# A change to a kernel

A Trainium2 kernel in raw Bass. Each change is traced through the code before it is run; then its result is given, and at the end why.

## The kernel

This version passes the check below. Parts that the changes do not touch are left out, as marked.

~~~python
import concourse.bass as bass
from concourse import mybir
from contextlib import ExitStack
F32 = mybir.dt.float32
I32 = mybir.dt.int32
BF16 = mybir.dt.bfloat16
F16 = mybir.dt.float16
ALU = mybir.AluOpType
ACT = mybir.ActivationFunctionType
AXX = mybir.AxisListType.X
ds = bass.ds
SP = mybir.EngineType.SP
# ... lines 13 to 15 left out
def build(nc, x, src, dst, W1, b1, W2, b2, ln1_g, ln1_b, ln2_g, ln2_b, ei_w1, ei_b1, ei_w2, ei_b2,
          eu_w1, eu_b1, eu_w2, eu_b2, lne_g, lne_b, ew_w, ew_b, L1_W, L1_b, out):
    P = 128
    N, D = x.shape
    E = src.shape[0]
    NT = -(-N // P)
    NPAD = NT * P
    FULL = N // NT
    REST = N - FULL * NT
    SUB = 4
    GE = SUB * P
    U = 4
# ... lines 28 to 33 left out
    NALL = NPAD + WIN
    SW = 32
    SMAXR = N // SW + 1
    HP = P // 2
    HT = NPAD // HP
    CW = 11
    CGE = 2 * P
    CG = 26
    CB = -(-E // (CGE * CG))
    CMAXR = N // CW + 1
    CT = 25
    CELLS = NT * CW
    CN = CG * CW
    QG = G * GE // CGE
    assert SUB * SW == P and STEPS % 4 == 1 and SUB * HT <= 512
    assert CB * CG <= QG and CB % 2 == 1 and CG % 2 == 0 and CGE <= 256
    ED = ei_w2.shape[0]
    WE = ED + WIN
    TRI = 3 * WIN
# ... lines 53 to 58 stand in the diff
    ctx = ExitStack()
    with ctx:
        sb = lambda n, s, d=F32: ctx.enter_context(nc.sbuf_tensor(n, s, d))
        sem = lambda n: ctx.enter_context(nc.semaphore(n))
        dram = lambda n, s, d=F32: nc.dram_tensor(n, s, d, kind="Internal").ap()
        rel_d = dram("rel_d", (EPAD,))
        span_d = dram("span_d", (G,), I32)
        base_d = dram("base_d", (G,), I32)
        deg_d = dram("deg_d", (2, NPAD))
        srcp_d = dram("srcp_d", (EPAD,), BF16)
        kept_d = dram("kept_d", (G, P, SUB * D))
        cbase_d = dram("cbase_d", (QG,), I32)
        cspan_d = dram("cspan_d", (QG,), I32)
        cell_d = dram("cell_d", (P, K))
        x_d = dram("x_d", (NPAD, D))
        tab_p = dram("tab_p", (NPAD, ED + D))
# ... lines 75 to 80 stand in the diff
        area = counts_sb[:, NT * D:2 * NT * D]
        counts = counts_sb[:, :].bitcast(BF16).rearrange("p (b t n) -> p b t n", b=2, t=NT)
        big = area[:, :].rearrange("p (t d) -> p t d", d=D)
        rows_first = counts_sb[:, 0:2 * U * SUB * (ED + D)].rearrange("p (s u j f) -> p s u j f", s=2, u=U, j=SUB)
        rows_again = counts_sb[:, 0:2 * U * SUB * (PR + D)].rearrange("p (s u j f) -> p s u j f", s=2, u=U, j=SUB)
        assert 2 * U * SUB * (ED + D) <= NT * D and 2 * U * SUB * (PR + D) <= 2 * NT * D and WE <= P
        rows_kept = area[:, 0:2 * U * SUB * D].rearrange("p (s u e) -> p s u e", s=2, u=U)
        o1 = 2 * U * SUB * D
        hotp = area[:, o1:o1 + 2 * GE].bitcast(BF16).rearrange("p (s e) -> p s e", s=4)
        o2 = o1 + 2 * GE
        srcp_row = area[:, o2:o2 + 2 * GE].bitcast(BF16).rearrange("p (s e) -> p s e", s=4)
        assert o2 + 2 * GE <= NT * D
        spare = 2 * NT * D
        sw_ids = counts_sb[:, spare:spare + U * SUB * SW // 2].bitcast(F16).rearrange("p (w c) -> p w c", w=SW)
        spare += U * SUB * SW // 2
        dinv_h3 = counts_sb[:, spare:spare + 3 * HT // 2].bitcast(BF16).rearrange("p (k t) -> p k t", k=3)
        spare += 3 * HT // 2
        dinv_h = counts_sb[:, spare:spare + HT]
        rest_h = counts_sb[:, spare + HT:spare + 3 * HT].rearrange("p (k t) -> p k t", k=2)
# ... lines 100 to 110 left out
        o6 = GE
        win_hit = pieces[:, o6:o6 + U * SUB * SW // 2].bitcast(BF16).rearrange("p (w c) -> p w c", w=SW)
        o6 += U * SUB * SW // 2
        rel_h = pieces[:, o6:o6 + K // 2].bitcast(F16)
        o6 += K // 2
        hotw = pieces[:, o6:o6 + 2 * U * SUB * SW].rearrange("p (s w c) -> p s w c", s=2, w=SW)
        o6 += 2 * U * SUB * SW
        parts = pieces[:, o6:o6 + 2 * U * D].rearrange("p (s f) -> p s f", s=2)
        o6 += 2 * U * D
        folded = pieces[:, o6:o6 + 2 * U * SW].rearrange("p (s w) -> p s w", s=2)
        o6 += 2 * U * SW
        junk = pieces[:, o6:o6 + U * SUB * HT].rearrange("p (j t) -> p j t", j=U * SUB)
        o6 += U * SUB * HT
        o5 = 0
        rel_rows = pieces[:, o5:o5 + 2 * U * GE].rearrange("p (s u e) -> p s u e", s=2, u=U)
        o5 += 2 * U * GE
        rel_row = rel_rows[0:TRI, :, :, :]
        srct = sb("srct", [P, K])
# ... lines 129 to 135 stand in the diff
        ew = sb("ew", [P, K])
        rawz = sb("rawz", [P, K])
        tmpb = sb("tmpb", [P, K])
        idx = sb("idx", [P, 4, U * SUB], I32)
        o_idx = 3 * NT * D // 2 - K
        idx_all = pieces[:, o_idx:o_idx + K].bitcast(I32)
        o9 = 3 * NT * D // 2
        hotd = pieces[:, o9:o9 + U * SUB * WIN].rearrange("p (w c) -> p w c", w=WIN)
        o9 += U * SUB * WIN
        hot = pieces[:, o9:o9 + U * SUB * WIN // 2].bitcast(BF16).rearrange("p (w c) -> p w c", w=WIN)
        o9 += U * SUB * WIN // 2
        win = tmpb[:, 0:2 * U * D].rearrange("p (s u f) -> p s u f", s=2, u=U)
        win3 = tmpb[0:TRI, 2 * U * D:2 * U * D + U * ED].bitcast(BF16).rearrange("p (s u f) -> p s u f", s=2, u=U)
        wu = sb("wu", [ED, D])
        wts = sb("wts", [P, U * SUB])
        ones_col = sb("ones_col", [P, 1])
        ones_half = sb("ones_half", [P, 1], BF16)
        st16 = sb("st16", [P, U * SUB, 6])
# ... lines 154 to 187 left out
        dinv = sb("dinv", [P, NT])
# ... lines 189 to 225 left out
        s_dve = sem("dve_step")
        s_act = sem("act_step")
        s_pe = sem("pe_step")
        s_idx = sem("idx_copied")
# ... lines 230 to 243 left out
        s_keep = [[sem(f"rows_kept{s}_{u}") for u in range(U)] for s in range(2)]
# ... lines 245 to 248 left out
        s_w = sem("weight_times_dinv")
# ... lines 250 to 258 left out
        s_pads = sem("pads_set")
# ... lines 260 to 274 left out
        s_turned = sem("turned_copied")
        s_proj = sem("tiles_projected")
        s_tab = sem("table_tiles_ready")
        s_col = sem("index_tiles_turned")
        s_cols = sem("index_columns_copied")
        s_aggr = sem("aggregates_multiplied")
        s_aggs = sem("aggregates_scaled")
        s_gelu = sem("gelu_done")
        s_aff = sem("rows_shifted")
        s_tab2 = sem("second_tiles_ready")
        s_xb = sem("x_shifted")
        s_cast = sem("first_piece_made")
        s_cast2 = sem("second_piece_made")
        s_rest = sem("rest_made")
        s_split = sem("third_piece_made")
        s_code = sem("codes_made")
        s_upper = sem("upper_half_marked")
        s_stats2 = sem("x_statistics")
        s_var2 = sem("x_variance")
# ... lines 294 to 299 stand in the diff
                    s_relu, s_u, s_urelu, s_z, s_zcp, s_sum, s_acc, s_stage, s_sig, s_sqrt, s_kept,
                    *sum(s_keep, []), s_sq, s_oh, s_look, s_pick, s_w, s_hit, s_built, s_count, s_prod, s_staged, s_fold, s_pads, s_dsts, s_srcs, *s_x,
                    s_weights, s_consts, s_bias, s_rel, s_relq, s_srcq, s_span, s_stats, s_var, s_scaled, s_norm, s_turn,
# ... lines 303 to 309 stand in the diff
            nc.gpsimd.sem_clear(range(all_sems[0].num, all_sems[0].num + len(all_sems)))
            nc.all_engine_barrier()
        def chain(eng, sm):
            n = [0]
            def link(ins):
                n[0] += 1
                ins.then_inc(sm, 1)
                eng.wait_ge(sm, n[0])
            return link
        GROW = U * GE
        FILL = 4
        SLOTS = U * SUB
        NF = SLOTS // FILL
        QS = GROW // CGE
        TB = GE // P
        CHUNKS = [(c * TB, min(TB, NT - c * TB)) for c in range(-(-NT // TB))]
        NC = len(CHUNKS)
        PIECES = [(0, 3 * TB), (3 * TB, 6 * TB), (6 * TB, 9 * TB), (9 * TB, NT)]
        piece_of = lambda t: min(t // (3 * TB), 3)
# ... lines 329 to 354 left out
        span_row = ew[0:1, 0:G].bitcast(I32)
# ... lines 356 to 360 left out
        rstd, shift0 = dinv, cinv
# ... lines 362 to 376 left out
        with nc.Block() as block:
            @block.gpsimd
            def _(pool):
                nc.gpsimd.memset(gdst_i[96:GP, E - EFULL:GROW], N).then_inc(s_pads, 1)
                pool.wait_ge(s_pads, 1)
                nc.gpsimd.memset(gsrc_i[96:GP, E - EFULL:GROW], 0).then_inc(s_pads, 1)
                pool.wait_ge(s_pads, 2)
                nc.gpsimd.memset(x_sb[96:P, REST:NT, :], 0.0).then_inc(s_pads, 1)
                pool.wait_ge(s_pads, 3)
                nc.gpsimd.memset(acc[:, NPAD:NALL], 0.0)
                nc.gpsimd.memset(stage[:, :, :], 0.0).then_inc(s_pads, 1)
# ... lines 388 to 397 left out
                def three_parts(c):
# ... lines 399 to 403 left out
                    if c >= 2:
                        pool.wait_ge(s_parted[c % 2], 16 * (c // 2))
                    nc.gpsimd.tensor_copy(to[0], q).then_inc(s_part, 1)
                    pool.wait_ge(s_part, 4 * c + 1)
                    nc.gpsimd.tensor_tensor(rest, q, to[0], ALU.subtract).then_inc(s_part, 1)
                    pool.wait_ge(s_part, 4 * c + 2)
                    nc.gpsimd.tensor_copy(to[1], rest).then_inc(s_part, 1)
                    pool.wait_ge(s_part, 4 * c + 3)
                    nc.gpsimd.tensor_tensor(to[2], rest, to[1], ALU.subtract).then_inc(s_part, 1)
# ... lines 413 to 415 left out
            def _(sp):
                sp.wait_ge(s_pads, 3)
# ... lines 418 to 429 left out
                sp.wait_ge(s_pads, 4)
                sp.dma_start(tab_q[NPAD:NALL, :, :], zeros[:, 0:3 * ED // 2].bitcast(BF16).rearrange("p (k f) -> p k f", k=3)
                             ).then_inc(s_store, 16)
                sp.dma_start(tab_s[NPAD:NALL, :], zeros[:, 0:D]).then_inc(s_store, 16)
# ... lines 434 to 444 left out
                for k, (a, b) in enumerate(PIECES):
# ... lines 446 to 449 left out
                    for c in range(0 if k == 0 else LAST_OF[k - 1], LAST_OF[k]):
                        c0, n = CHUNKS[c]
                        sp.wait_ge(s_part, 4 * c + 4)
                        sp.dma_start(tab_q[0:NPAD, :, :].rearrange("(p t) k f -> p t k f", t=NT)[:, c0:c0 + n, :, :],
                                     q_parts[:, c % 2, 0:n, :, :]).then_inc(s_parted[c % 2], 16)
# ... lines 455 to 458 left out
                sp.wait_ge(s_parted[0], 16 * ((NC + 1) // 2))
                sp.wait_ge(s_parted[1], 16 * (NC // 2))
                sp.wait_ge(s_store, 16 * (4 + 1 + 8 + 2))
            @block.scalar
            def _(act):
# ... lines 464 to 504 left out
                for f in range(0, 4 * NF):
                    dest = (idx_all, srct, rel, cell_cols)[f // NF]
# ... lines 507 to 521 left out
            def _(pe):
# ... lines 523 to 557 left out
                pe.wait_ge(s_dve, 2)
                nc.tensor.transpose(pd[0][0:ED, 0:ED], eiw[:, :], ident[0:ED, 0:ED])
                nc.tensor.transpose(pd[0][0:ED, 256:256 + P], wv[:, 0:ED], ident[:, :]).then_inc(s_t, 1)
                pe.wait_ge(s_dve, 3)
# ... lines 562 to 571 left out
            def _(dve):
# ... lines 573 to 582 left out
                nc.vector.tensor_scalar(neg_p[0:HP, :], iota_c[0:HP, :], float(ED), -1.0, ALU.add, ALU.mult)
                nc.vector.tensor_scalar(neg_p[HP:P, :], iota_c[HP:P, :], float(ED - HP), -1.0, ALU.add, ALU.mult)
                nc.vector.tensor_reduce(fold, ident[:, :].rearrange("p (j w) -> p w j", w=SW), axis=AXX, op=ALU.add)
                nc.vector.tensor_copy(iota_row0[:, :], iota_i[:, :])
                nc.vector.tensor_copy(iota_col0[:, :], iota_c[:, :])
                nc.vector.tensor_scalar(iota_third0[:, :], iota_c[:, :], float(ED - 1), 1.0 / 3.0, ALU.add, ALU.mult
# ... lines 589 to 595 left out
                rel_link(nc.vector.tensor_reduce(gmin, v, axis=AXX, op=ALU.min))
                rel_link(nc.vector.tensor_reduce(gmax, v, axis=AXX, op=ALU.max))
# ... lines 598 to 604 left out
                def statistics(k):
# ... lines 606 to 614 left out
                    var_link(nc.vector.scalar_tensor_tensor(gap[:, a:b], gap[:, a:b], 0.25, gap[:, a:b],
                                                            ALU.mult, ALU.mult))
                    var_link(nc.vector.tensor_tensor(var[:, a:b], ve, vo, ALU.add))
                    var_link(nc.vector.scalar_tensor_tensor(var[:, a:b], var[:, a:b], 1.0 / D, gap[:, a:b],
                                                            ALU.mult, ALU.add))
                def scales(k):
# ... lines 621 to 623 left out
                    scale_link(nc.vector.scalar_tensor_tensor(shift0[:, a:b], mean[:, a:b], -0.5, rstd[:, a:b],
                                                              ALU.mult, ALU.mult))
# ... lines 626 to 639 left out
                src_link(nc.vector.tensor_scalar(gq, gsrc, 1.0 / HT, None, ALU.mult))
# ... lines 641 to 649 left out
                src_link(nc.vector.scalar_tensor_tensor(gt, gq, -float(HT), gsrc, ALU.mult, ALU.add))
# ... lines 651 to 653 left out
                src_link(nc.vector.scalar_tensor_tensor(gt, gneg, float(HT), gt, ALU.mult, ALU.add))
# ... lines 655 to 659 left out
                relq_link(nc.vector.tensor_reduce(cmin, relc, axis=AXX, op=ALU.min))
                biased(7)
                relq_link(nc.vector.tensor_reduce(cmax, relc, axis=AXX, op=ALU.max))
# ... lines 663 to 676 left out
                nc.vector.tensor_tensor(eib2[:, 1:2], eib2[:, 0:1], eub2[:, :], ALU.add).then_inc(s_dve, 1)
                nc.vector.tensor_tensor(lvec[:, 3:4], lvec[:, 0:1], lvec[:, 2:3], ALU.mult).then_inc(s_dve, 1)
                dve.wait_ge(s_dve, 2)
                nc.vector.tensor_copy(prod[:, 0:1], lvec[:, 3:4])
                nc.vector.tensor_scalar(wwb[:, :], ones[:, :], lvec[:, 2:3], None, ALU.mult)
                nc.vector.tensor_scalar(ewT[:, ED:P], ones[:, 0:P - ED], eib2[:, 0:1], None, ALU.mult)
                nc.vector.tensor_scalar(ezT[:, ED:P], ones[:, 0:P - ED], eib2[:, 1:2], None, ALU.mult)
                nc.vector.tensor_tensor(prod[:, 1:2], lvec[:, 1:2], lvec[:, 2:3], ALU.mult)
# ... lines 685 to 687 left out
                nc.vector.tensor_copy(euwT[:, :], pd[0][0:ED, 256:256 + P]).then_inc(s_dve, 1)
# ... lines 689 to 696 left out
                nc.vector.tensor_scalar(hsgw[:, :], pd[1][:, 140:141], 0.5, None, ALU.mult)
# ... lines 698 to 700 left out
                link(nc.vector.tensor_reduce(rounds_sb[:, 0:1], span_row, axis=AXX, op=ALU.max))
                link(nc.vector.tensor_scalar(rounds_sb[:, 1:2], rounds_sb[:, 0:1], 5, None, ALU.arith_shift_right))
                link(nc.vector.tensor_scalar(rounds_sb[:, 2:3], rounds_sb[:, 1:2], 1, None, ALU.add))
                link(nc.vector.tensor_reduce(rounds_sb[:, 4:5], base_sb[:, :], axis=AXX, op=ALU.max))
                top = neg_top[0:1, 0:1]
                link(nc.vector.tensor_copy(top, rounds_sb[:, 4:5]))
                link(nc.vector.tensor_scalar(top, top, -float(CW // 2), 1.0 / CW, ALU.add, ALU.mult))
# ... lines 708 to 713 left out
        def reset_windows(clear_weights=False, clear_rows=0):
            with nc.Block() as block:
# ... lines 716 to 720 left out
                def _(dve):
# ... lines 722 to 725 left out
                    if clear_weights:
                        nc.vector.memset(ew[:, :], 0.0)
# ... lines 728 to 730 left out
        def next_windows(dve, link):
# ... lines 732 to 734 left out
            link(nc.vector.tensor_scalar(base_sb[:, 0:G], base_sb[:, 0:G], WIN, NPAD, ALU.add, ALU.min))
        def keep_rows(sp, rows, it, par, k, u, keep):
            sp.wait_ge(s_gat[par][u], 16 * SUB * (k + 1))
            sp.dma_start(kept_d[ds(it * U + u, 1), :, :].rearrange("o p (j d) -> (o p) j d", d=D),
                         rows[:, par, u, :, keep:keep + D]).then_inc(s_keep[par][u], 16)
        def gather_rows(pool, rows, table, width, free):
            def indices_of_two(it, k, half, first, n=2):
                if not first:
# ... lines 743 to 745 left out
                    pool.nop(nofuse=True)
                nc.gpsimd.tensor_copy(idx[:, 2 * half:2 * half + n, :].rearrange("p s c -> p (s c)"),
                                      idx_all[:, ds(it * U * SUB, n * U * SUB)]).then_inc(s_idx, 1)
                pool.wait_ge(s_idx, k + 1)
                pool.nop(nofuse=True)
            def step(it, par, k, half, first):
                for u in range(U):
                    if not first:
                        pool.wait_ge(free, done((it - 2) * U + u))
                        pool.nop(nofuse=True)
                        pool.wait_ge(s_keep[par][u], 16 * k)
                        pool.nop(nofuse=True)
                    for j in range(SUB):
                        pool.indirect_dma_start(
                            out=rows[:, par, u, j, 0:width], out_offset=None, in_=table,
                            in_offset=bass.IndirectOffsetOnAxis(ap=idx[:, 2 * half + par, u * SUB + j:u * SUB + j + 1], axis=0)
# ... lines 762 to 775 left out
        def bases_of(eng, it):
            return nc.values_load_multi_w_load_instructions(
                base_sb[0:1, ds(it * U, U)], engines=(eng,), min_val=0, max_val=NALL - WIN)[1]
        def edge_round(update):
# ... lines 780 to 785 left out
            with nc.Block() as block:
                @block.sync
                def _(sp):
# ... lines 789 to 800 left out
                    for u in range(U):
                        sp.wait_ge(s_keep[0][u], 16 * (STEPS // 2 + 1))
                        sp.wait_ge(s_keep[1][u], 16 * (STEPS // 2))
# ... lines 804 to 807 left out
                def _(dve):
# ... lines 809 to 818 left out
                    def take_z(it, par, u):
# ... lines 820 to 826 left out
                        else:
# ... lines 828 to 833 left out
                            nc.vector.scalar_tensor_tensor(te[:, u % 2, :, :].rearrange("p j f -> p (j f)"),
                                                           te[:, u % 2, :, :].rearrange("p j f -> p (j f)"), 0.0,
                                                           wl4[:, :, :].rearrange("p j f -> p (j f)"),
                                                           ALU.max, ALU.mult).then_inc(s_relu, 1)
                            dve.wait_ge(s_relu, done(i))
                            dve.wait_ge(s_sig, done(it - 1))
                            nc.vector.tensor_reduce(zl16[:, u * SUB:(u + 1) * SUB], te[:, u % 2, :, :],
                                                    axis=AXX, op=ALU.add).then_inc(s_zcp, 1)
                    def link(it, k, ins):
                        ins.then_inc(s_dve, 1)
                        dve.wait_ge(s_dve, it * LINKS + k)
                    def variance(it):
# ... lines 846 to 848 left out
                        link(it, 2, nc.vector.scalar_tensor_tensor(t16[:, :], t16[:, :], 0.25, t16[:, :],
                                                                   ALU.mult, ALU.mult))
                        link(it, 3, nc.vector.tensor_tensor(v16[:, :], ve, vo, ALU.add))
                        link(it, 4, nc.vector.scalar_tensor_tensor(v16[:, :], v16[:, :], 1.0 / ED, t16[:, :],
                                                                   ALU.mult, ALU.add))
                        link(it, 5, nc.vector.tensor_tensor(t16[:, :], me, mo, ALU.add))
                        dve.wait_ge(s_sig, done(it - 1))
                        link(it, 6, nc.vector.scalar_tensor_tensor(zl16[:, :], t16[:, :], hsgw[:, 0:1], zw16[:, :],
                                                                   ALU.mult, ALU.subtract))
                    def scale(it):
                        dve.wait_ge(s_sqrt, it + 1)
                        link(it, 7, nc.vector.reciprocal(v16[:, :], v16[:, :]))
                        link(it, 8, nc.vector.tensor_tensor(zl16[:, :], zl16[:, :], v16[:, :], ALU.mult))
                    def hot_of(it):
                        dve.wait_ge(s_sum, done(it - 1))
                        nc.vector.tensor_tensor(
                            hot[:, :, :], iota_row[:, :].unsqueeze(2).broadcast_to([P, WIN, U * SUB]),
                            rel[:, ds(it * U * SUB, U * SUB)].unsqueeze(1).broadcast_to([P, WIN, U * SUB]),
                            ALU.is_equal).then_inc(s_hot, 1)
                    def weigh_hot(it):
                        dve.wait_ge(s_sig, done(it))
                        dve.wait_ge(s_hot, done(it))
                        nc.vector.tensor_tensor(hotd[:, :, :], hot[:, :, :],
                                                wts[:, :].unsqueeze(1).broadcast_to([P, WIN, U * SUB]),
                                                ALU.mult).then_inc(s_hotd, 1)
                    def keep_weights(it):
                        dve.wait_ge(s_sig, done(it))
                        nc.vector.tensor_copy(rawz[:, ds(it * U * SUB, U * SUB)], wts[:, :]).then_inc(s_kept, 1)
                    def add(it, u, first):
# ... lines 878 to 880 left out
                        a = acc[0:1, ds(first, WIN)]
                        last = nc.vector.tensor_tensor(a, a, pd[0][0:1, u * WIN:(u + 1) * WIN], ALU.add)
                        if not update:
                            a = acc[WIN:WIN + 1, ds(first, WIN)]
# ... lines 885 to 933 left out
                def _(pe):
                    def t_of(it, par, k, u):
# ... lines 936 to 938 left out
                        pe.nop(nofuse=True)
# ... lines 940 to 949 left out
                        pe.nop(nofuse=True)
# ... lines 951 to 983 left out
                    def q_of(it, par, k, u):
# ... lines 985 to 988 left out
                        pe.nop(nofuse=True)
# ... lines 990 to 1022 left out
                def _(act):
                    for s_ in (s_sig,) + ((s_relu, s_urelu) if update else (s_hotT, s_sq)):
                        act.sem_inc(s_, CREDIT)
                    def windows_of(it, par, u, firsts):
                        i = it * U + u
                        act.dma_start(rel_row[:, par, u, :],
                                      rel_d[ds(i * GE, GE)].rearrange("(o e) -> o e", o=1)
                                      .broadcast_to([TRI, GE])).then_inc(s_win[par][u], 16)
                        act.dma_start(win3[:, par, u, :], tab_q[ds(firsts[u], WIN), :, :].rearrange("w k f -> (w k) f")
                                      ).then_inc(s_win[par][u], 16)
                        if update:
                            act.dma_start(win[ED:WE, par, u, :], tab_s[ds(firsts[u], WIN), :]).then_inc(s_win[par][u], 16)
# ... lines 1035 to 1038 left out
                    def hotT_by_distance(it, par, k, u, firsts=None):
# ... lines 1040 to 1049 left out
                        if firsts is not None:
                            windows_of(it + 1, 1 - par, u, firsts)
                    def root_of(it):
                        act.wait_ge(s_dve, it * LINKS + 4)
                        nc.scalar.activation(v16[:, :], v16[:, :], ACT.Sqrt, bias=eps_ln[:, 0:1]).then_inc(s_sqrt, 1)
                    def weights_of(it):
                        if update:
                            act.wait_ge(s_dve, it * LINKS + 8)
# ... lines 1058 to 1072 left out
                    def step(it, par, k, first, left=3):
                        if not update and left > 1:
                            firsts = bases_of(ACTE, it + 1)
                        if not update and left > 2:
                            next_firsts = bases_of(ACTE, it + 2)
                        if update and left > 2:
                            firsts = bases_of(ACTE, it + 2)
                        for u in range(U):
                            if not update and u + 2 < U:
                                hotT_by_distance(it, par, k, u + 2, firsts if left > 1 else None)
                            elif not update and left > 1:
                                hotT_by_distance(it + 1, 1 - par, k + par, u + 2 - U, next_firsts if left > 2 else None)
                            if update:
                                relus(it, u)
                            if update and left > 2:
# ... lines 1088 to 1109 left out
            end_stage()
            with nc.Block() as block:
                @block.vector
                def _(dve):
                    link = chain(dve, s_dve)
                    link(nc.vector.tensor_scalar(tmpb[:, :], rel[:, :], iota_row[:, 0:1], None, ALU.is_ge))
                    link(nc.vector.scalar_tensor_tensor(tmpb[:, :], rel[:, :], iota_row[:, WIN - 1:WIN], tmpb[:, :],
                                                        ALU.is_le, ALU.mult))
                    link(nc.vector.tensor_tensor(tmpb[:, :], tmpb[:, :], rawz[:, :], ALU.mult))
                    link(nc.vector.tensor_tensor(ew[:, :], ew[:, :], tmpb[:, :], ALU.add))
                    next_windows(dve, link)
            end_stage()
        def sum_kept_round(x_again=False):
            looked = [pt[0], pt[1], pu[0], pu[1]]
            parts_bank, fold_bank = pz, pd
            NS = U * SUB
            PAIRS = U // 2
            SUMS = 2 * U * SUB
            def sums_to(i):
# ... lines 1129 to 1134 stand in the diff
                    step(2 * q + 1, 1, q, 1, STEPS)
                    step(2 * q + 2, 0, q + 1, 1, STEPS)
                step(STEPS - 2, 1, (STEPS - 3) // 2, 1, 2)
                step(STEPS - 1, 0, (STEPS - 1) // 2, 1, 1)
            with nc.Block() as block:
                @block.sync
                def _(sp):
                    def load(it, par):
                        for q in range(PAIRS):
                            sp.wait_ge(s_sq, done(it * PAIRS + q - 2 * PAIRS))
                            for h in range(2):
                                sp.dma_start(srcp_row[h * HP:(h + 1) * HP, par * PAIRS + q, :],
                                             srcp_d[ds((it * U + 2 * q + h) * GE, GE)].rearrange("(o e) -> o e", o=1)
                                             .broadcast_to([HP, GE])).then_inc(s_win[par][q], 16)
                        for u in range(U):
                            i = it * U + u
                            sp.wait_ge(s_sum, sums_to(i - 2 * U))
                            sp.dma_start(rows_kept[:, par, u, :], kept_d[ds(i, 1), :, :].rearrange("o p f -> (o p) f")
                                         ).then_inc(s_gat[par][u], 16)
                    def step(it, par, k, before, left):
                        if left > 1:
                            load(it + 1, 1 - par)
                    load(0, 0)
                    if x_again:
                        sp.wait_ge(s_pads, 1)
# ... lines 1160 to 1164 left out
                def _(act):
# ... lines 1166 to 1188 left out
                    def step(it, par, k, before, left):
                        if before:
                            stage_parts(it - 1, 1 - par)
                        if left > 2:
                            one_hots(it + 2, par, k + 1)
                        if before:
                            stage_folded(it - 1, 1 - par)
                    one_hots(0, 0, 0)
                    one_hots(1, 1, 0)
                    two_by_two(act, step)
                    stage_parts(STEPS - 1, 0)
                    stage_folded(STEPS - 1, 0)
                @block.tensor
                def _(pe):
                    pe.sem_inc(s_sum, SUMS)
                    pe.sem_inc(s_look, 3 * CREDIT)
                    pe.sem_inc(s_fold, CREDIT)
                    def look(it, par):
                        for q in range(PAIRS):
                            n = it * PAIRS + q
                            pe.wait_ge(s_oh, done(n))
                            pe.wait_ge(s_pick, done(it * U + 2 * q + 1 - U))
                            v = hotp[:, par * PAIRS + q, :].rearrange("n (j p) -> n j p", j=SUB)
# ... lines 1212 to 1222 stand in the diff
                        pe.wait_ge(s_stage, done(it - 2))
                        for u in range(U):
                            pe.wait_ge(s_gat[par][u], 16 * (k + 1))
                            for j in range(SUB):
                                nc.tensor.matmul(parts_bank[par][j * SW:(j + 1) * SW, u * D:(u + 1) * D],
                                                 hotw[:, par, :, u * SUB + j],
                                                 rows_kept[:, par, u, j * D:(j + 1) * D],
                                                 start=True, stop=True).then_inc(s_sum, 1)
                    def fold_windows(it, par):
                        pe.wait_ge(s_stage, done(it))
                        pe.wait_ge(s_staged, done(it - 2))
                        for u in range(U):
                            mm = nc.tensor.matmul(fold_bank[par][:, u * SW:(u + 1) * SW], parts[:, par, u * D:(u + 1) * D],
                                                  fold, start=True, stop=True)
                        mm.then_inc(s_fold, 1)
                    def step(it, par, k, before, left):
                        if left > 1:
                            look(it + 1, 1 - par)
                        sums(it, par, k)
                        if before:
                            fold_windows(it - 1, 1 - par)
                    look(0, 0)
                    two_by_two(pe, step)
                    fold_windows(STEPS - 1, 0)
                @block.vector
                def _(dve):
                    link = chain(dve, s_dve)
                    for s_ in (s_hot, s_pick, s_w, s_hit):
                        dve.sem_inc(s_, CREDIT)
                    link(nc.vector.tensor_scalar(rel_h, rel[:, :], s_off[:, 0:1], 2.0 * SW, ALU.subtract, ALU.min))
                    def window_hits(it):
                        dve.wait_ge(s_hot, done(it - 1))
# ... lines 1255 to 1273 stand in the diff
                        dve.wait_ge(s_sum, sums_to((it - 2) * U + U - 1))
                        nc.vector.tensor_tensor(hotw[:, par, :, :], win_hit,
                                                wr[:, :].unsqueeze(1).broadcast_to([P, SW, NS]),
                                                ALU.mult).then_inc(s_hot, 1)
# ... lines 1278 to 1293 stand in the diff
                            i = it * U + u
                            a = acc[:, ds(firsts[u], SW)]
                            pool.wait_ge(s_acc, done(i - 1 + U))
                            nc.gpsimd.tensor_tensor(a, a, folded[:, par, u * SW:(u + 1) * SW],
                                                    ALU.add).then_inc(s_acc, 1)
                    two_by_two(pool, step)
            end_stage()
            with nc.Block() as block:
                @block.vector
                def _(dve):
                    nc.vector.tensor_scalar(s_off[:, :], s_off[:, :], float(SW), None, ALU.add)
                    nc.vector.tensor_scalar(base_sb[:, 0:G], base_sb[:, 0:G], SW, NPAD, ALU.add, ALU.min)
            end_stage()
        def count_round():
            built = [[pt[0], pt[1]], [pu[0], pu[1]]]
            halves = ((0, CT), (CT, NT))
            code = tmpb
            with nc.Block() as block:
                @block.vector
                def _(dve):
                    link = chain(dve, s_dve)
                    dve.sem_inc(s_hit, CREDIT)
                    link(nc.vector.tensor_scalar(rawz[:, :], rel[:, :], 0.0, None, ALU.is_ge))
                    link(nc.vector.scalar_tensor_tensor(rawz[:, :], rel[:, :], float(CW - 1), rawz[:, :],
                                                        ALU.is_le, ALU.mult))
                    link(nc.vector.tensor_tensor(code[:, :], srct[:, :], rel[:, :], ALU.add))
                    link(nc.vector.tensor_tensor(code[:, :], code[:, :], rawz[:, :], ALU.mult))
                    with dve.Fori(0, CB) as b:
                        for g in range(CG):
                            i = b * CG + g
                            dve.wait_ge(s_built, done(i - 2))
                            for j in range(2):
                                nc.vector.tensor_scalar(hit_p[:, g % 2, j, :], part_ids[:, :],
                                                        ew[:, ds(i * 2 + j, 1)], None, ALU.is_equal)
                                last = nc.vector.tensor_scalar(hit_c[:, g % 2, j, :], cell_ids[:, :],
                                                               code[:, ds(i * 2 + j, 1)], None, ALU.is_equal)
# ... lines 1330 to 1395 left out
                def _(pool):
                    pool.sem_inc(s_acc, CREDIT + CG)
                    def batch(b, par):
                        pool.wait_ge(s_staged, done(b))
                        for g0 in range(0, CG, U):
                            n = min(U, CG - g0)
                            firsts = nc.values_load_multi_w_load_instructions(
                                base_sb[0:1, ds(b * CG + g0, n)], engines=(POOL,), min_val=0, max_val=NPAD)[1]
                            for g in range(g0, g0 + n):
                                a = acc[:, ds(firsts[g - g0], CW)]
# ... lines 1406 to 1413 left out
            with nc.Block() as block:
                @block.vector
                def _(dve):
                    link = chain(dve, s_dve)
                    link(nc.vector.tensor_scalar(rel[:, :], rel[:, :], float(CW), None, ALU.subtract))
                    link(nc.vector.tensor_scalar(base_sb[:, :], base_sb[:, :], CW, NPAD, ALU.add, ALU.min))
# ... lines 1420 to 1426 left out
        acc_tiles = acc[:, 0:NPAD].rearrange("f (p t) -> f t p", t=NT)
# ... lines 1428 to 1436 left out
        def variance(dve, sm, h, lanes, mean_, gap_, var_):
# ... lines 1438 to 1442 left out
            nc.vector.scalar_tensor_tensor(gap_[:, a:b], gap_[:, a:b], 0.25, gap_[:, a:b],
                                           ALU.mult, ALU.mult).then_inc(sm, 1)
            nc.vector.tensor_tensor(var_[:, a:b], ve, vo, ALU.add).then_inc(sm, 1)
            dve.wait_ge(sm, 5 * h + 4)
            nc.vector.scalar_tensor_tensor(var_[:, a:b], var_[:, a:b], 1.0 / D, gap_[:, a:b],
                                           ALU.mult, ALU.add).then_inc(sm, 1)
        def row_scales(dve, s_root, sm, h, mean_, var_, rstd_, shift_):
# ... lines 1450 to 1453 left out
            nc.vector.scalar_tensor_tensor(shift_[:, a:b], mean_[:, a:b], -0.5, rstd_[:, a:b],
                                           ALU.mult, ALU.mult).then_inc(sm, 1)
# ... lines 1456 to 1483 left out
        def scale_aggregates(dve, c, bias):
            a, n = CHUNKS[c]
            dve.wait_ge(s_aggr, c + 1)
            for k in range(n):
                last = nc.vector.scalar_tensor_tensor(h_sb[:, a + k, :], pt[c % 2][:, k * P:(k + 1) * P],
                                                      dinv[:, a + k:a + k + 1], rowv[:, bias, :], ALU.mult, ALU.add)
# ... lines 1490 to 1500 left out
        def finish_first():
# ... lines 1502 to 1504 left out
            with nc.Block() as block:
# ... lines 1506 to 1533 left out
                def _(dve):
                    def affine(c):
# ... lines 1536 to 1538 left out
                        nc.vector.tensor_tensor(v, v, bc_rows(2, n), ALU.mult).then_inc(s_aff, 1)
# ... lines 1540 to 1608 left out
                def _(sp):
                    rows_of = lambda d_: d_.rearrange("(p t) f -> p t f", t=NT)
                    for k, (a, b) in enumerate(PIECES):
# ... lines 1612 to 1616 left out
                        sp.dma_start(rows_of(tab_s[0:NPAD, :])[:, a:b, :], both[:, a:b, D:2 * D]).then_inc(s_store, 16)
                    sp.wait_ge(s_store, 16 * 3 * len(PIECES))
            end_stage()
        def finish_second():
            staged_, turned_, rest_, lanes, (mean_, gap_, var_, rstd_, shift_, *_) = room(area)
            code = tmpb
            with nc.Block() as block:
                @block.gpsimd
                def _(pool):
# ... lines 1626 to 1635 left out
                    def codes():
                        link = chain(pool, s_code)
                        pool.wait_ge(s_upper, 2)
                        link(nc.gpsimd.tensor_scalar(ew[:, :], ew[:, :], 1.0 / NT, 0.25, ALU.mult, ALU.add))
                        link(nc.gpsimd.tensor_scalar(ew[:, :], ew[:, :], ROUND, ROUND, ALU.add, ALU.subtract))
                        link(nc.gpsimd.tensor_tensor(ew[:, :], ew[:, :], code[:, :], ALU.add))
                        link(nc.gpsimd.tensor_scalar(code[:, :], code[:, :], -float(NT * CW), 1.0, ALU.mult, ALU.add))
                        link(nc.gpsimd.tensor_scalar(srct[:, :], srct[:, :], float(CW), None, ALU.mult))
# ... lines 1644 to 1673 left out
                def _(dve):
                    def affine(c):
# ... lines 1676 to 1678 left out
                        nc.vector.tensor_tensor(v, v, bc_rows(4, n), ALU.mult).then_inc(s_aff, 1)
# ... lines 1680 to 1695 left out
                    nc.vector.tensor_tensor(ew[:, :], idx_all, srct[:, :], ALU.subtract).then_inc(s_upper, 1)
# ... lines 1697 to 1796 left out
        def finish_last():
            staged_ = room(pieces)[0]
            norms, scales_ = s1, s2
            with nc.Block() as block:
# ... lines 1801 to 1809 left out
                def _(dve):
                    def bundle(c):
                        a, n = CHUNKS[c]
                        dve.wait_ge(s_aggr, c + 1)
                        for k in range(n):
                            last = nc.vector.scalar_tensor_tensor(big[:, a + k, :], pt[c % 2][:, k * P:(k + 1) * P],
                                                                  cinv[:, a + k:a + k + 1], h_sb[:, a + k, :],
                                                                  ALU.mult, ALU.add)
                        last.then_inc(s_aggs, 1)
                    def sum_squares(c):
                        a, n = CHUNKS[c]
                        dve.wait_ge(s_sq, c + 1)
                        nc.vector.tensor_reduce(norms[:, a:a + n], h_sb[:, a:a + n, :], axis=AXX, op=ALU.add).then_inc(s_stats, 1)
# ... lines 1823 to 1880 left out
        def transpose_project(source, weight=None, width=D, into=None, add=False, to_acc=False):
# ... lines 1882 to 1888 left out
            with nc.Block() as block:
                @block.tensor
                def _(pe):
# ... lines 1892 to 1894 left out
                    def turn(b, par, n):
                        pe.wait_ge(s_stage, done(b))
                        pe.wait_ge(s_dve, done(b - 2))
# ... lines 1898 to 1901 left out
                    def product(b, par, n):
                        if not to_acc:
                            pe.wait_ge(s_dve, done(b))
# ... lines 1905 to 1924 left out
                def _(dve):
                    dve.sem_inc(s_dve, CREDIT)
                    def one(b, par, n):
                        dve.wait_ge(s_pe, done(b))
                        if to_acc:
                            nc.vector.tensor_copy(
                                acc[:, 0:NPAD].rearrange("f (p t) -> f t p", t=NT)[:, ds(b * TB, n), :],
                                slots(pt[par], n)).then_inc(s_dve, 1)
                        else:
                            dve.wait_ge(s_u, done(b - 2))
                            nc.vector.tensor_copy(turned[:, par, 0:n * P], pt[par][:, 0:n * P]).then_inc(s_dve, 1)
# ... lines 1936 to 1941 left out
                def _(act):
# ... lines 1943 to 1945 left out
                    def fetch(b, par, n):
                        act.wait_ge(s_pe, done(b - 2))
                        act.nop(nofuse=True)
                        nc.scalar.activation(slots(staged[:, par, :], n), source[:, ds(b * TB, n), :],
                                             ACT.Copy).then_inc(s_stage, 1)
                    def take(b, par, n):
                        if not to_acc:
                            act.wait_ge(s_u, done(b))
                            act.nop(nofuse=True)
                            nc.scalar.activation(into[:, ds(b * TB, n), 0:width],
                                                 slots(pu[par], n)[:, :, 0:width], ACT.Copy).then_inc(s_act, 1)
                    fetch(0, 0, TB)
                    fetch(1, 1, TB)
                    with act.Fori(0, FULLS // 2 - 1) as q:
                        fetch(2 * q + 2, 0, TB)
                        take(2 * q, 0, TB)
                        fetch(2 * q + 3, 1, TB)
                        take(2 * q + 1, 1, TB)
                    for b, n in tails:
                        fetch(b, b % 2, n)
                    take(FULLS - 2, 0, TB)
                    take(FULLS - 1, 1, TB)
                    for b, n in tails:
                        take(b, b % 2, n)
# ... lines 1970 to 1975 stand in the diff
                    sp.dma_start(deg_d[0:1, :], acc[0:1, 0:NPAD]).then_inc(s_store, 16)
                    if not again:
                        sp.dma_start(deg_d[1:2, :], acc[WIN:WIN + 1, 0:NPAD]).then_inc(s_store, 16)
                    sp.wait_ge(s_store, 16 if again else 32)
                    for r_, d_ in ((0, dinv), (1, cinv))[0:1 if again else 2]:
                        sp.dma_start(d_[:, :], deg_d[r_, :].rearrange("(p t) -> p t", t=NT)).then_inc(s_load, 16)
                    for h in range(2):
# ... lines 1983 to 1988 stand in the diff
                    dve.wait_ge(s_load, loads)
                    if not again:
                        link(nc.vector.tensor_scalar(cinv[:, :], cinv[:, :], 1.0, None, ALU.max))
                        link(nc.vector.reciprocal(cinv[:, :], cinv[:, :]))
                    dve.wait_ge(s_act, 2)
                    link(nc.vector.reciprocal(dinv[:, :], dinv[:, :]))
                    link(nc.vector.reciprocal(dinv_h, dinv_h))
                    link(nc.vector.tensor_copy(dinv_h3[:, 0, :], dinv_h))
                    link(nc.vector.tensor_tensor(rest_h[:, 0, :], dinv_h, dinv_h3[:, 0, :], ALU.subtract))
                    link(nc.vector.tensor_copy(dinv_h3[:, 1, :], rest_h[:, 0, :]))
                    link(nc.vector.tensor_tensor(rest_h[:, 1, :], rest_h[:, 0, :], dinv_h3[:, 1, :], ALU.subtract))
                    link(nc.vector.tensor_copy(dinv_h3[:, 2, :], rest_h[:, 1, :]))
                    link(nc.vector.tensor_tensor(big, h_sb[:, :, :], bc_t(dinv), ALU.mult))
                @block.scalar
                def _(act):
                    act.wait_ge(s_load, loads)
                    nc.scalar.activation(dinv[:, :], dinv[:, :], ACT.Sqrt, bias=1.0).then_inc(s_act, 1)
                    nc.scalar.activation(dinv_h, dinv_h, ACT.Sqrt, bias=1.0).then_inc(s_act, 1)
# ... lines 2007 to 2045 left out
~~~

## The check

Each version is built for the chip and then run in the instruction-level simulator with its race detector on. The run must end, and the outputs must be finite and agree with the reference within bounds. A version can fail by a data race, a semaphore race, a deadlock, NaN or inf, wrong values, a read of memory that it has not written, or a refusal by the build. The simulator fills memory that was never written with NaN and refuses most reads of bytes that still belong to an earlier tile. The race detector takes semaphore waits and drains, with what follows from them, as order. Queue order serves between TensorE's matmuls and transposes, except in the row-tile case below; on another engine it does not order a compute instruction's write after an earlier compute instruction's read, whatever the distance. It also counts as data races, when nothing orders them, two engines on one PSUM bank and 32-partition quadrant, reads included; two matmuls from different row tiles of one tiling mode into one bank and quadrant; and two Pool instructions in which different Q7 cores both read or both write the same 16 partitions, the cores being counted from each operand's start partition. A wait on an engine's compute instruction covers its earlier compute instructions. Most reads of SBUF or PSUM bytes last written under another tensor's name are refused, padding included.

## Change 1, to the kernel above

~~~diff
--- before.py
+++ after.py
@@ -53,6 +53,7 @@
     PR = ED + D
     K = G * SUB
     CREDIT = 4
+    FETCHED = 2
     LN_EPS = 1e-5
     def done(i):
         return i + 1 + CREDIT
@@ -75,6 +76,7 @@
         tab_q = dram("tab_q", (NALL, 3, ED), BF16)
         tab_pr = dram("tab_pr", (NPAD, PR + D))
         tab_s = dram("tab_s", (NALL, D))
+        dinv_d = dram("dinv_d", (NPAD, 1))
         counts_sb = sb("counts", [P, NT * CN])
         x_sb = counts_sb[:, 0:NT * D].rearrange("p (t d) -> p t d", d=D)
         h_sb = sb("h_sb", [P, NT, D])
@@ -129,7 +131,7 @@
         iota_t = sb("iota_t", [P, HT])
         neg_p = sb("neg_p", [P, 1])
         s_off = sb("s_off", [P, 1])
-        wd = sb("wd", [P, U * SUB])
+        wd = sb("wd", [P, 2, U * SUB])
         wr = sb("wr", [P, U * SUB])
         acc = sb("acc", [P, NALL])
         rel = sb("rel", [P, K])
@@ -294,6 +296,7 @@
         s_sqrt2 = sem("x_roots")
         s_scaled2 = sem("x_scales")
         s_norm2 = sem("x_normalized")
+        s_dinv = [sem(f"dinv_fetched{k}") for k in range(2)]
         s_part = sem("q_part_made")
         s_parted = [sem(f"q_parts_stored{k}") for k in range(2)]
         all_sems = [s_load, s_store, s_pool, s_dve, s_act, s_pe, s_idx, *sum(s_gat, []), *sum(s_win, []), s_hotT, s_hot, s_hotd, s_t,
@@ -303,7 +306,7 @@
                     s_turned, s_proj, s_tab, s_col, s_cols,
                     s_aggr, s_aggs, s_gelu, s_aff, s_tab2, s_xb, s_cast, s_cast2, s_rest,
                     s_split, s_code, s_upper, s_stats2, s_var2, s_sqrt2, s_scaled2, s_norm2,
-                    s_part, *s_parted]
+                    *s_dinv, s_part, *s_parted]
         assert sorted(s.num for s in all_sems) == list(range(all_sems[0].num, all_sems[0].num + len(all_sems)))
         def end_stage():
             nc.gpsimd.dma_reset()
@@ -1129,6 +1132,8 @@
                 return SUB * (i + 1) + SUMS
             def looked_to(i):
                 return i + 1 + 3 * CREDIT
+            def tiles_of(u):
+                return SUB - FETCHED if u == U - 1 else SUB
             def two_by_two(eng, step):
                 step(0, 0, 0, 0, STEPS)
                 with eng.Fori(0, (STEPS - 3) // 2) as q:
@@ -1212,11 +1217,13 @@
                             for j in range(SUB):
                                 for k in range(3):
                                     for h in range(2):
+                                        if j >= tiles_of(2 * q + h):
+                                            continue
                                         mm = nc.tensor.matmul(looked[2 * q + h][:, j * HT:(j + 1) * HT],
                                                               v[h * HP:(h + 1) * HP, j, :],
                                                               dinv_h3[h * HP:(h + 1) * HP, k, :],
                                                               start=(k == 0), stop=(k == 2))
-                                        if j == SUB - 1 and k == 2:
+                                        if j == tiles_of(2 * q + h) - 1 and k == 2:
                                             mm.then_inc(s_look, 1)
                     def sums(it, par, k):
                         pe.wait_ge(s_hot, done(it))
@@ -1255,19 +1262,20 @@
                         nc.vector.tensor_tensor(win_hit, sw_ids,
                                                 rel_h[:, ds(it * NS, NS)].unsqueeze(1).broadcast_to([P, SW, NS]),
                                                 ALU.is_equal).then_inc(s_hit, 1)
-                    def pick(it, u):
+                    def pick(it, par, u):
                         i = it * U + u
                         dve.wait_ge(s_look, looked_to(it * U + u // 2 * 2 + 1))
                         dve.wait_ge(s_w, done(it - 1))
-                        for j in range(SUB):
+                        for j in range(tiles_of(u)):
                             last = nc.vector.scalar_tensor_tensor(
                                 junk[:, u * SUB + j, :], iota_t[:, :], srct[:, ds(i * SUB + j, 1)],
                                 looked[u][:, j * HT:(j + 1) * HT], ALU.is_equal, ALU.mult,
-                                accum_out=wd[:, u * SUB + j:u * SUB + j + 1])
+                                accum_out=wd[:, par, u * SUB + j:u * SUB + j + 1])
                         last.then_inc(s_pick, 1)
-                    def weigh(it):
+                    def weigh(it, par, k):
                         dve.wait_ge(s_pick, done(it * U + U - 1))
-                        nc.vector.tensor_tensor(wr[:, :], wd[:, :], ew[:, ds(it * NS, NS)], ALU.mult).then_inc(s_w, 1)
+                        dve.wait_ge(s_dinv[par], 16 * FETCHED * (k + 1))
+                        nc.vector.tensor_tensor(wr[:, :], wd[:, par, :], ew[:, ds(it * NS, NS)], ALU.mult).then_inc(s_w, 1)
                     def hot_of(it, par):
                         dve.wait_ge(s_w, done(it))
                         dve.wait_ge(s_hit, done(it))
@@ -1278,16 +1286,37 @@
                     def step(it, par, k, before, left):
                         window_hits(it)
                         for u in range(U):
-                            pick(it, u)
-                        weigh(it)
+                            pick(it, par, u)
+                        weigh(it, par, k)
                         hot_of(it, par)
                     two_by_two(dve, step)
                 @block.gpsimd
                 def _(pool):
                     if x_again:
                         nc.gpsimd.memset(x_sb[96:P, REST:NT, :], 0.0).then_inc(s_pads, 1)
+                        pool.wait_ge(s_pads, 1)
                     pool.sem_inc(s_acc, CREDIT + U)
+                    def fetch_dinv(it, par, k):
+                        if k is not None:
+                            pool.wait_ge(s_dinv[par], 16 * FETCHED * k)
+                            pool.nop(nofuse=True)
+                        nc.gpsimd.tensor_copy(idx[:, par, 0:FETCHED], idx_all[:, ds(it * NS + NS - FETCHED, FETCHED)]
+                                              ).then_inc(s_idx, 1)
+                        pool.wait_ge(s_idx, it + 1)
+                        pool.nop(nofuse=True)
+                        if k is not None:
+                            pool.wait_ge(s_w, done(it - 2))
+                            pool.nop(nofuse=True)
+                        for f in range(FETCHED):
+                            pool.indirect_dma_start(
+                                out=wd[:, par, NS - FETCHED + f:NS - FETCHED + f + 1], out_offset=None, in_=dinv_d,
+                                in_offset=bass.IndirectOffsetOnAxis(ap=idx[:, par, f:f + 1], axis=0)
+                            ).then_inc(s_dinv[par], 16)
+                    fetch_dinv(0, 0, None)
+                    fetch_dinv(1, 1, None)
                     def step(it, par, k, before, left):
+                        if left > 2:
+                            fetch_dinv(it + 2, par, k + 1)
                         pool.wait_ge(s_staged, done(it))
                         firsts = bases_of(POOL, it)
                         for u in range(U):
@@ -1970,6 +1999,7 @@
             end_stage()
         def degrees(again):
             loads = 48 if again else 64
+            dinv_at = 1 if again else 3
             with nc.Block() as block:
                 @block.sync
                 def _(sp):
@@ -1983,6 +2013,9 @@
                         sp.dma_start(dinv_h[h * HP:(h + 1) * HP, :],
                                      deg_d[0, :].rearrange("(p t) -> p t", t=HT)).then_inc(s_load, 16)
                     sp.wait_ge(s_load, loads)
+                    sp.wait_ge(s_dve, dinv_at)
+                    sp.dma_start(dinv_d.rearrange("(p t) o -> p (t o)", t=NT), dinv[:, :]).then_inc(s_keep[0][0], 16)
+                    sp.wait_ge(s_keep[0][0], 16)
                 @block.vector
                 def _(dve):
                     link = chain(dve, s_dve)
~~~

### Trace

1. Hunks in order.
   - `FETCHED = 2`, a constant.
   - `dinv_d`, a new DRAM table `(NPAD, 1)`.
   - `wd` grows from `[P, U*SUB]` to `[P, 2, U*SUB]`, 64 bytes more per partition.
   - `s_dinv`, two semaphores, created after `s_norm2` and also added to `all_sems`.
   - `tiles_of(u)`: 2 for u = 3, else 4.
   - `look` skips tiles j = 2, 3 of u = 3 and moves that u's `s_look` increment.
   - `pick` and `weigh` take a parity, and `weigh` waits on `s_dinv[par]`.
   - GpSimd gains `fetch_dinv`, with `idx`, `idx_all`, `s_idx`, `s_w` and indirect DMAs into `wd`, plus a wait on `s_pads`.
   - `degrees` stores `dinv` to `dinv_d`, with `s_dve` and `s_keep[0][0]`.

2. Semaphore list. The new names are created before `s_part` and placed before it in `all_sems`; the assertion compares sorted numbers, so the set stays contiguous. `sem_clear` spans the same range, so both new semaphores are cleared by each `end_stage`.

3. Store in `degrees`. Is `dinv` final when it is read? In the first call the chain links are cinv max (1), cinv reciprocal (2), then `reciprocal(dinv)` (3), so `dinv_at = 3`. In the second call the cinv links are absent, so the reciprocal is link 1 and `dinv_at = 1`. Later links write `dinv_h`, `dinv_h3`, `rest_h` and `big`, not `dinv`; `big` only reads it. ACT's Sqrt precedes through `dve.wait_ge(s_act, 2)`. The transfer is ordered and awaited at 16 on `s_keep[0][0]`, which is in the cleared list.

4. Layout. `dinv` is loaded by `"(p t) -> p t"` with t = NT and stored by `"(p t) o -> p (t o)"`, so row n of `dinv_d` is node n. The whole `[P, NT]` tile is loaded, so every row of the table is written. The second call rewrites it before the second summation.

5. Indices. `gather_rows` uses `idx_all[:, ds(it * U * SUB, ...)]` and column `u * SUB + j`. The fetch uses `it*NS + NS - 2`, two columns: u = 3, j = 2 and 3. For it = 0 these are columns 14 and 15; for it = STEPS-1 the end is STEPS*16 = K. They match `srct[:, ds(i * SUB + j, 1)]` for the skipped tiles. Are they node numbers? The same integers index the node tables in the gathers, and `finish_second` forms `idx_all - srct` with `srct` the remainder from HT. Pad sources are set to 0, a valid row.

6. Is `idx_all` overwritten in this round? It ends at 3·NT·D/2 within `pieces`. From GE on, the summation's buffers there run through `win_hit`, `rel_h`, `hotw`, `parts`, `folded` and `junk`. The numeric end cannot be formed because D, N and E are not printed. `finish_second`, which follows the summation with `x_again`, still reads `idx_all`, so the layout needs it preserved through this round.

7. `look` counts. For q = 1, u = 3 increments after j = 1, k = 2, and u = 2 after j = 3, k = 2: two increments per pair, as before. `pick` waits `looked_to(it * U + u // 2 * 2 + 1)`. With it = 0 that is 2 + 12 for u = 0, 1 and 4 + 12 for u = 2, 3. Does the reversed order within the pair expose an early read? No: u = 2 also waits for all four. The two heads lie in different row groups, but each has its own increment, and the full count requires both. Their outputs are separate tensors in `looked`. The ACT lines that recycle `hotp` are left out; after both increments every matmul of the pair is complete.

8. `wd` coverage. For u = 0, 1, 2 `pick` writes columns 0 to 11; for u = 3 it writes 12 and 13; the two DMAs write 14 and 15. `weigh` reads all sixteen after `s_pick` and `s_dinv`. Nothing unwritten is read, and the concurrent writes hit disjoint bytes.

9. `s_dinv` by hand. Fetch 0 takes parity 0 to 32; fetch 1 takes parity 1 to 32. Step 0 has k = 0, so `weigh` needs 32. Its GpSimd side calls `fetch_dinv(2, 0, 1)`, which waits 32, copies indices, waits `s_w` at `done(0)` = 5, then issues, reaching 64. Step 1 (k = 0) fetches 3 on parity 1. Step 2 (parity 0, k = 1) needs 64. In the loop q gives `(2q+1, 1, q)` and `(2q+2, 0, q+1)`, the same relation. The last loop step, STEPS-3, fetches STEPS-1. Steps STEPS-2 and STEPS-1 have left = 2 and 1 and fetch nothing. Could one DMA's partial count satisfy a wait? Both DMAs share a semaphore, but only the full sum of 32 per fetch is awaited, and the next fetch on that parity starts only after that sum and after `s_w`. That keeps clear of the in-flight mixing which the Trainium skill's DMA page warns of.

10. Overwrites. A DMA for step it+2 writes the parity that `weigh(it)` read, and `s_w` at `done(it)` closes it. The `tensor_copy` into `idx[:, par, 0:2]` could clash with an earlier DMA still reading indices; the `16 * FETCHED * k` wait covers both. The copy itself is awaited by `s_idx` at it+1: 1, 2, then 3 for fetch 2, matching one increment per call. DVE's next `pick` on a parity waits `s_w` at `done(it - 1)`, which is after `weigh(it - 2)`.

11. `s_w` reaches 4 by DVE's credit, then one per step; only DVE increments it, so the pool's wait has one meaning. `s_pads` at 1 after the memset is now awaited by both SP and GpSimd, harmlessly.

12. Does GpSimd waiting on `s_w` create a cycle? At step it it has finished all adds through it-1. `weigh(it)` needs `look(it)`, issued by TensorE in step it-1 before its sums, and data fetched earlier. The preceding `hot_of(it-1)` needs sums of it-3. Folding behind that needs `s_staged` of earlier steps, freed by adds already done. No edge returns to fetch it+2. For the last trips no fetch is made.

13. Legality. The Pool operands are SBUF and DRAM only, indirect DMA belongs to GpSimd, and the index is a `[P, 1]` slice as in `gather_rows`. Each scattered run is 4 bytes, slow but allowed; 128 short rows per DMA is small. `accum_out` on `wd[:, par, c:c+1]` stays one column.

14. Weighing. No fault emerged. The riskiest access is the indirect DMA into `wd[:, par, 14:16]` two steps ahead; `pool.wait_ge(s_w, done(it - 2))` closes the overwrite, and `dve.wait_ge(s_dinv[par], 16 * FETCHED * (k + 1))` the read. What remains open is unprinted: ACT's `one_hots` waits and any other use of `wd`. The forecast is a pass.

Verdict before the run: it passes the check (chance of passing: 86 in 100).

### Result

The version passed the check. It also gave the right result on a Trainium2 chip.

## Why change 1 passed

A near version failed with a data race:

~~~text
RaceCondition: Serialization hazard (Pool instruction with Q7 core 0 writing SBUF partitions 96-111 then Pool instruction with Q7 core 6 writing SBUF partitions 96-111): the earlier instruction is Pool instruction #4125 and engine Pool is only synchronized with Pool instructions through #4124 when the current instruction issues; two Q7 cores both reading, or both writing, the same 16 SBUF partitions at the same time can corrupt data and hang the Pool engine (seen on trn2 hardware). Make the Pool engine wait for the earlier instruction's completion before it issues the current one.
Earlier instruction:
[cut]
~~~

From that version to this one:

~~~diff
--- before.py
+++ after.py
@@ -1295,4 +1295,5 @@
                     if x_again:
                         nc.gpsimd.memset(x_sb[96:P, REST:NT, :], 0.0).then_inc(s_pads, 1)
+                        pool.wait_ge(s_pads, 1)
                     pool.sem_inc(s_acc, CREDIT + U)
                     def fetch_dinv(it, par, k):
~~~

The riskiest place is at the start of the GpSimd block when `x_again` is true. `memset(x_sb[96:P, REST:NT, :], 0.0)` starts at partition 96, so core 0 serves partitions 96-111. The first `fetch_dinv` now follows almost at once. Its `tensor_copy` into `idx[:, par, 0:FETCHED]` starts at partition 0, so core 6 writes those same 16 partitions. The addresses differ, but the rule in the check and the message concerns two cores both writing one group of 16 partitions.

`pool.wait_ge(s_pads, 1)` makes GpSimd wait for the memset's own increment. The near version differs only by lacking that line. Its message names core 0, then core 6, both writing 96-111, with Pool synchronized through #4124 and the earlier instruction #4125. The text is cut before it prints the instructions, but the memset is the only Pool write in this block that starts at partition 96, and the one added line waits on that memset, so the pair is this memset and the first index copy.

Before the change, the first compute instruction after the memset was the `acc` add behind `pool.wait_ge(s_staged, done(it))`. That was likely ordered indirectly: SP waits on `s_pads` before its later row loads, and the matmuls over those loads precede the first fold. The SP loop call is not printed.

The trace in hindsight. The forecast was right, but no step closed the risk that the near version exposes. Step 11 met the deciding line and passed over it: "now awaited by both SP and GpSimd, harmlessly". It never compared the memset's start partition 96 with the index copy's start 0. Step 14 named the DMA into `wd` as the riskiest access instead.

The counts of 32 per fetch, `done(0)` = 5, and 14 and 16 on `s_look` recount correctly.

Step 6 could not form the extent of `pieces`, step 5 inferred the index meaning from other uses, and steps 7 and 14 leaned on unprinted ACT waits. The passing run settles these doubts for this input in the simulator, and the chip result was also right.

To carry over. When a change puts a new Pool compute instruction soon after another, count the Q7 cores from each operand's start partition. If different cores both read or both write the same 16 partitions, look for a wait on the earlier instruction, even where the buffers differ.
